# Three-layer graph neural network over 12500 nodes and 400000 edges

A Trainium2 kernel in raw Bass, and a series of changes to it. Each change is traced through the code, then its result is given.

Programs for sync, gpsimd, vector, scalar and tensor run side by side and are ordered by semaphores; `link` also makes Vector wait for its own previous instruction. Pool gathers 25 windows of packed edges into `win`, and Vector and Scalar split them, five windows at a time, into `row_key`, `col_key` and `weight` in the shared `arena`. The Tensor engine transposes each of the 25 tiles into the PSUM banks of `key_bank`, from which Scalar (`keep_mains`) and Vector (`keep_overs`) copy the two halves into `keys`. A build loop of 49 trips turns `keys` into one-hot operands, multiplies them into edge counts and stores these in `counts_dram`. The layers then load the counts through a four-slot ring and multiply them with the messages, while a verdict chooses whether a general edge-by-edge path runs as well.

## The inputs

The reference program's inputs, by name, type and shape:

~~~text
x: float32 [12500, 64]
src: int32 [400000]
dst: int32 [400000]
L0_gnn_W1: float32 [3, 64, 64]
L0_gnn_b1: float32 [3, 64]
L0_gnn_W2: float32 [3, 64, 64]
L0_gnn_b2: float32 [3, 64]
L0_gnn_Wf: float32 [64, 64]
L0_gnn_bf: float32 [64]
~~~

## The kernel

This version passes the check below. Parts that the changes do not touch are left out, as marked.

~~~python
from contextlib import ExitStack
import numpy as np
import concourse.bass as bass
from concourse import mybir
from concourse.alu_op_type import AluOpType as ALU
F32, F16, F8 = mybir.dt.float32, mybir.dt.float16, mybir.dt.float8e4
I32, U16, U8 = mybir.dt.int32, mybir.dt.uint16, mybir.dt.uint8
ACT = mybir.ActivationFunctionType
AX = mybir.AxisListType
ds = bass.ds
P = 128
N, D, L, E = 12500, 64, 3, 400000
KT = -(-N // P)
NP = KT * P
TAIL = N - (KT - 1) * P
GN = 4
HALF = NP // 2
HALF_T = KT // 2
HI = P // GN
LO = HALF // HI
TG = P // GN
MAIN, OVER = 128, 64
WIN = MAIN + OVER
GRAN = 16
ROWS = E // GRAN
FAN = 128
TOP = -(-ROWS // FAN)
LAST_START = ROWS - WIN // GRAN
WT = -(-KT * TG // P)
KG = 5
PAIRS = TG // 2
TRIO = 3
WAVE = 4
MAINS = 2 * WAVE
WKEYS = WAVE * TRIO
BATCH = 2
KINDS = 3
KEYS = KINDS * PAIRS * TRIO
NIBBLE = 16
COUNT_UNIT = 2.0 ** -9
LO_BITS = 9
PK = 100
PC = E // PK
ROUND = 12582912.0
BIG = 1 << 24
HOTS = 4
PSLOTS = 3
BUILD = KT // 2
TB = PAIRS // BATCH
IB = 2 * TB
TW = PAIRS // WAVE
IW = 2 * TW
WB = WAVE // BATCH
KEEP_LAG = 2
WITH = LO + 2
NB = 448
SBB = 4
SBC = NB * SBB
SBH = SBC // 2
SBT = SBC // P
SB = NP // SBC
CK = 7
CH = KT // CK
RING = 4
WIDE = 2
SLOT_LOADS = [len(range(s, CH, RING)) for s in range(RING)]
ORDER = [c for c in range(CH) if c % SB < SB - 1] + [SB - 1, CH - 1]
EARLY = CH - 2
EARLY_PEAKS = 2 * (SB - 1)
SCALED = 2.0 ** 10
SCALED_LIMIT = 2.0 ** 15
EPS = 1e-5
LN_SUM_TO_MEAN = 1.0 / D
def gnn_kernel(nc, x, src, dst, W1, b1, W2, b2, Wf, bf, out):
    ctx = ExitStack()
    with ctx:
        def sb(name, shape, dt):
            return ctx.enter_context(nc.sbuf_tensor(name, shape, dt))
        def sem(name):
            return ctx.enter_context(nc.semaphore(name))
        def scratch(name, shape, dt):
            return nc.dram_tensor(name, shape, dt, kind="Internal").ap()
# ... lines 83 to 120 left out
        ARENA = 95232
        arena = sb("arena", [P, ARENA], U8)
        def view(at, shape, dt, rows=P):
            size = {F32: 4, I32: 4, F16: 2, U8: 1}[dt]
            n = size * int(np.prod(shape))
            assert at % 4 == 0 and at + n <= ARENA
            v = arena[0:rows, at:at + n].bitcast(dt)
            if len(shape) == 2:
                v = v.rearrange("p (a b) -> p a b", a=shape[0])
            if len(shape) == 3:
                v = v.rearrange("p (a b c) -> p a b c", a=shape[0], b=shape[1])
            return v, at + n
        dst_t, at = view(0, [PC], I32, PK)
        src_t, at = view(at, [PC], I32, PK)
        pa, at = view(at, [PC], F32, PK)
        pb, at = view(at, [PC], F32, PK)
        pc, at = view(at, [PC], I32, PK)
        firsts, at = view(at, [ROWS // PK], I32, PK)
        first_i, at = view(at, [TOP], I32, 1)
        first_f, at = view(at, [TOP], F32, 1)
        keys, at = view(0, [KINDS, 4 * WT, KEYS // KINDS], F16)
        win, end = view(at, [WT, WIN], I32)
        win_row, end = view(end, [KG, WIN], I32)
        win_rowf = win_row.bitcast(F32)
        fan = hT[:, 0:WT * FAN].bitcast(I32).rearrange("p (t f) -> p t f", f=FAN)
        compare = hT[:, 0:WT * TOP].rearrange("p (t f) -> p t f", f=TOP)
        compare_fan = hT[:, WT * FAN:2 * WT * FAN].rearrange("p (t f) -> p t f", f=FAN)
        col_key, end = view(ARENA - 2 * KINDS * WT * 2 * P, [WT, 2 * P], F16)
        row_key, end = view(end, [WT, 2 * P], F16)
        weight, end = view(end, [WT, 2 * P], F16)
        assert end <= ARENA
        hot_c, at = view(at, [HOTS, WKEYS, WITH], F16)
        hot_r, at = view(at, [HOTS, WKEYS, P], F16)
        stage, at = view(at, [2 * TG, LO], U8)
        key_now = sb("key_now", [P, 2, KEYS, 2], F16)
        over_weight = sb("over_weight", [P, 2, TW, WAVE], F32)
        hS = sb("hS", [D, 2 * P], F32)
# ... lines 158 to 180 left out
        e_srcf, at = view(at, [1], F32)
        e_seen, at = view(at, [1], F32)
        e_msg, at = view(at, [D], F32)
        e_agg, at = view(at, [D], F32)
        e_diag, at = view(at, [P], F32)
        e_same, at = view(at, [P], F32)
        e_before, at = view(at, [P], F32)
        below, at = view(at, [P], F32)
        ps = ctx.enter_context(nc.psum_tensor("ps", [P, 8, 512], F32))
        s = {n: sem(n) for n in (
            "dst_loaded", "src_loaded", "x_loaded", "weights_loaded", "constants_made", "pad_made", "x_padded",
            "firsts_made", "firsts_stored", "tops_loaded", "tops_cast", "tops_spread",
            "packed_made", "packed_stored", "rows_found", "fans_gathered", "starts_found",
            "vector_chain", "variance_made", "root_made", "h0_made", "h0_stored", "h0_turned", "h0_kept", "h_zeroed",
            "quotients_made", "x_centred", "squares_made", "columns_found", "columns_kept",
            "keys_made", "keys_turned", "mains_kept", "overs_kept", "keys_copied", "overs_copied", "rows_made", "hots_made", "overs_weighted", "inverses_made", "batch_multiplied", "batch_kept",
            "counts_stored_0", "counts_stored_1",
            "h_copied", "hidden0_done", "hidden0_kept", "message0_done", "message_kept",
            "peak_found", "peak_made", "peak_shared", "scale_made", "upper_made", "parts_made",
            "counts_unpacked", "counts_used", "sums_done", "sums_read", "u_done", "u_kept", "h_done", "h_kept", "h_saved",
            "v_done", "v_kept", "m_done", "m_kept", "x_again", "out_done", "out_made", "out_read", "out_stored",
            "good_made", "good_shared", "verdict",
        )}
        gs = {n: sem("general_" + n) for n in (
            "tensor", "scalar", "vector", "loaded", "stored", "zeros_made", "agg_cleared", "below_made")}
        es = [{n: sem(f"edges_{n}_{l}") for n in (
            "dst_loaded", "src_loaded", "messages", "sums", "vector", "tensor", "added")} for l in range(L)]
        windows_gathered = [sem(f"windows_gathered_{n}") for n in range(WT // KG)]
        counts_loaded = [sem(f"counts_loaded_{r}") for r in range(RING)]
        counts_stored = [s["counts_stored_0"], s["counts_stored_1"]]
        chain = [0]
        def link(ins, eng):
            chain[0] += 1
            ins.then_inc(s["vector_chain"], 1)
            eng.wait_ge(s["vector_chain"], chain[0])
        passed = {e: sem(f"waits_passed_{e}") for e in ("sync", "scalar", "tensor", "gpsimd")}
        def wait_alone(eng, semaphore, value):
            eng.wait_ge(semaphore, value)
            if not isinstance(value, int):
                eng.sem_inc(passed[{"SP": "sync", "Activation": "scalar", "PE": "tensor", "Pool": "gpsimd"}[eng.engine.name]], 1)
        TILE_SIGNALS = {"tensor": [3] + [6] * (L - 1) + [4], "scalar": [2] + [4] * (L - 1) + [3],
                        "vector": [2] + [3] * (L - 1) + [3], "loaded": [16] + [32] * (L - 1) + [48],
                        "stored": [16] + [32] * (L - 1) + [16]}
        EDGE_CHUNKS = E // P
        def tiles_before(kind, l, t):
            each = TILE_SIGNALS[kind]
            return t * each[l + 1] + KT * sum(each[:l + 1])
        def general(eng, tile, edges):
            eng.wait_ge(s["verdict"], 1)
            fine = eng.value_load(good_i[0:1, 0:1], min_val=0, max_val=1)
            with eng.If(fine < 1):
                for l in range(-1, L):
                    if tile is not None:
                        with eng.Fori(0, KT - 1) as i:
                            tile(l, i)
                        tile(l, KT - 1)
                    if edges is not None and l < L - 1:
                        edges(l + 1)
        def key_bank(n):
            banks = ps[:, 4 + 2 * (n % 2):6 + 2 * (n % 2), :].rearrange("p two n -> p (two n)").bitcast(F16).rearrange(
                "p (two n) -> p two n", two=2)
            return banks[:, :, 0:KINDS * P].rearrange("p two (j g) -> p two j g", g=P)
        def key_rows(n):
            return keys[:, :, 4 * n:4 * n + 4, :].rearrange("p j k (b c) -> p j (k b) c", c=WKEYS)
        block = ctx.enter_context(nc.Block())
        @block.sync
        def _(sp):
            sp.dma_start(dst_t, dst.rearrange("(p c) -> p c", p=PK)).then_inc(s["dst_loaded"], 16)
            sp.dma_start(src_t, src.rearrange("(p c) -> p c", p=PK)).then_inc(s["src_loaded"], 16)
            weights = [(W1s[0:D], W1.rearrange("l k m -> k l m")), (W1s[D:P], W1.rearrange("l k m -> k l m")),
                       (W2s[:], W2.rearrange("l k m -> k l m")), (Wfs[:], Wf), (b1s[:], b1.rearrange("l d -> d l")),
                       (b2s[:], b2.rearrange("l d -> d l")),
                       (b2row[:], b2.rearrange("l d -> (l d)").partition_broadcast(P)), (bfrow[:], bf.partition_broadcast(P))]
            for to, frm in weights:
# ... lines 255 to 263 left out
            with nc.allow_non_contiguous_dma(reason="one number of each row"):
                sp.dma_start(first_i, firsts_dram.rearrange("(p r f) -> p r f", p=1, f=FAN)[:, :, 0]).then_inc(
                    s["tops_loaded"], 16)
            sp.wait_ge(s["packed_made"], 1)
            sp.dma_start(packed_dram.rearrange("(p c) -> p c", p=PK), pc).then_inc(s["packed_stored"], 16)
            sp.wait_ge(s["h0_made"], 1)
            sp.dma_start(h0_dram.rearrange("(k p) d -> p k d", p=P), msg[:]).then_inc(s["h0_stored"], 16)
            with sp.Fori(0, BUILD) as i:
                for u in range(2):
                    wait_alone(sp, s["batch_kept"], i * IB + (u + 1) * TB)
                    sp.dma_start(counts_dram[ds(i * 2 + u, 1)].rearrange("k g p n -> p (k g) n"),
                                 stage[:, u * TG:(u + 1) * TG, :]).then_inc(counts_stored[u], 16)
            sp.wait_ge(counts_stored[0], 16 * BUILD)
            sp.wait_ge(counts_stored[1], 16 * BUILD)
            sp.wait_ge(s["keys_copied"], 2 * (BUILD + 1))
            sp.wait_ge(s["overs_copied"], 2 * (BUILD + 1))
            def load_stretch(sbase, l, first):
                g = sbase + l * SB
                for c in range(CH):
                    r = c % RING
                    if c >= RING:
                        wait_alone(sp, s["counts_unpacked"], g * CH + (c - RING + 1))
                    elif not first:
                        before = max(k for k in range(CH) if k % RING == r)
                        wait_alone(sp, s["counts_unpacked"], g * CH + (before + 1 - CH))
                    sp.dma_start(ring[:, r, :].rearrange("p (k n) -> p k n", k=CK),
                                 counts_rows[ORDER[c]][:, :, ds(sbase * SBH, SBH)]).then_inc(counts_loaded[r], 16)
            def load_x(sbase):
                for w in range(2):
                    sp.dma_start(x_t[:, 7 * w:7 * w + 7, :],
                                 x[ds((sbase - 1) * SBH + w * HALF, SBH), :].rearrange("(k p) d -> p k d", p=P)).then_inc(
                        s["x_again"], 16)
# ... lines 296 to 338 left out
            def edges(l):
                sp.wait_ge(gs["stored"], tiles_before("stored", l, 0))
                sp.wait_ge(gs["zeros_made"], 1)
                sp.dma_start(agg_dram.rearrange("(k p) d -> p k d", p=P), msg[:]).then_inc(gs["agg_cleared"], 16)
                sp.wait_ge(gs["agg_cleared"], 16 * (l + 1))
                with sp.Fori(0, EDGE_CHUNKS) as c:
                    sp.dma_start(e_dst, dst[ds(c * P, P)].unsqueeze(1)).then_inc(es[l]["dst_loaded"], 16)
                    sp.dma_start(e_src, src[ds(c * P, P)].unsqueeze(1)).then_inc(es[l]["src_loaded"], 16)
                    wait_alone(sp, es[l]["added"], c * 16 + 16)
            general(sp, tile, edges)
        @block.gpsimd
        def _(pool):
# ... lines 351 to 360 left out
            pool.wait_ge(s["constants_made"], 5)
            nc.gpsimd.tensor_copy(ident16[:], ident[:]).then_inc(s["constants_made"], 1)
            pool.wait_ge(s["constants_made"], 6)
            pool.wait_ge(s["tops_loaded"], 16)
# ... lines 365 to 368 left out
            pool.dma_start(msg[0:TAIL, KT - 1, :], x[(KT - 1) * P:N, :]).then_inc(s["x_loaded"], 16)
            pool.wait_ge(s["rows_found"], 1)
            pool.wait_ge(s["firsts_stored"], 32)
            for t in range(WT):
                pool.indirect_dma_start(fan[:, t, :], None, firsts_dram.rearrange("(r f) -> r f", f=FAN),
                                        bass.IndirectOffsetOnAxis(ap=row_i[:, t:t + 1], axis=0)).then_inc(
                    s["fans_gathered"], 16)
            pool.wait_ge(s["starts_found"], 1)
            pool.wait_ge(s["packed_stored"], 16)
            for t in range(WT):
                pool.indirect_dma_start(win[:, t, :], None, packed_dram.rearrange("(r f) -> r f", f=GRAN),
                                        bass.IndirectOffsetOnAxis(ap=start_i[:, t:t + 1], axis=0)).then_inc(
                    windows_gathered[t // KG], 16)
            nc.gpsimd.memset(hT[D:P, :], 0.0).then_inc(s["h_zeroed"], 1)
            pool.wait_ge(s["h_zeroed"], 1)
            pool.wait_ge(s["h0_kept"], -(-KT // 4))
            pool.wait_ge(s["mains_kept"], WT)
            pool.wait_ge(s["overs_kept"], WT)
            def copy_keys(i, u, first):
                if not first:
                    pool.wait_ge(s["hots_made"], ((i - 1) * 2 + u + 1) * TW)
                tile_keys = keys[:, :, ds(i * 2 + u, 1), :].rearrange("p j a k -> p j (a k)")
                nc.gpsimd.tensor_copy(
                    key_now[:, u, :, :].rearrange("p (j k) two -> p j k two", j=KINDS),
                    tile_keys.unsqueeze(3).to_broadcast([P, KINDS, KEYS // KINDS, 2])).then_inc(
                    s["keys_copied"], 1)
                if not first:
                    pool.wait_ge(s["overs_weighted"], ((i - 1) * 2 + u + 1) * TB)
                weights = tile_keys[:, 2, :].rearrange("p (b c) -> p b c", c=WKEYS)[:, :, MAINS:WKEYS]
                nc.gpsimd.tensor_copy(over_weight[:, u, :, :], weights).then_inc(s["overs_copied"], 1)
            def prepare(i, first):
                if not first:
                    pool.wait_ge(s["hidden0_done"], i)
                nc.gpsimd.tensor_copy(hS[:], hT[0:D, ds(i * 2 * P, 2 * P)]).then_inc(s["h_copied"], 1)
                for q in range(IW):
                    u, slot = q // TW, q % HOTS
                    if q % TW == 0:
                        wait_alone(pool, s["keys_copied"], i * 2 + u + 1)
                    if not first or q >= HOTS:
                        wait_alone(pool, s["batch_multiplied"], i * IB + (q - HOTS + 1) * WB)
# ... lines 409 to 419 left out
            def share_peak(l):
                pool.wait_ge(s["peak_made"], l + 1)
                nc.gpsimd.partition_all_reduce(scal[:, l, 1:2], scal[:, l, 0:1], P, bass.bass_isa.ReduceOp.max).then_inc(
                    s["peak_shared"], 1)
            def save_h(l, i):
                pool.wait_ge(s["h_kept"], (i + l * SB) * SBB + SBB)
                for w in range(2):
                    nc.gpsimd.tensor_copy(hT[0:D, ds(i * SBH + w * HALF, SBH)], hN[:, w * SBH:(w + 1) * SBH]).then_inc(
                        s["h_saved"], 1)
# ... lines 429 to 437 left out
            def edges(l):
                if l == 0:
                    nc.gpsimd.affine_select(out=below, in_=ones[:], compare_op=ALU.is_gt, fill=0.0, base=0,
                                            pattern=[[-1, P]], channel_multiplier=1).then_inc(gs["below_made"], 1)
                with pool.Fori(0, EDGE_CHUNKS) as c:
                    wait_alone(pool, es[l]["dst_loaded"], c * 16 + 16)
                    pool.indirect_dma_start(e_msg, None, m_dram, bass.IndirectOffsetOnAxis(ap=e_dst, axis=0)).then_inc(
                        es[l]["messages"], 16)
                    wait_alone(pool, es[l]["src_loaded"], c * 16 + 16)
                    pool.indirect_dma_start(e_agg, None, agg_dram, bass.IndirectOffsetOnAxis(ap=e_src, axis=0)).then_inc(
                        es[l]["sums"], 16)
                    wait_alone(pool, es[l]["vector"], c * 7 + 7)
                    pool.indirect_dma_start(agg_dram, bass.IndirectOffsetOnAxis(ap=e_to, axis=0), e_agg, None,
                                            bounds_check=NP - 1, oob_is_err=False).then_inc(es[l]["added"], 16)
            general(pool, None, edges)
        @block.vector
        def _(dve):
# ... lines 455 to 467 left out
            link(v.tensor_scalar(row[:], cnt[:], -1.0, 0.0, ALU.add, ALU.max), dve)
            v.tensor_copy(row_i[:], row[:]).then_inc(s["rows_found"], 1)
            dve.wait_ge(s["quotients_made"], 1)
            link(v.tensor_scalar(pb, pa, ROUND, ROUND, ALU.add, ALU.subtract), dve)
# ... lines 472 to 475 left out
            link(v.tensor_scalar(dst_t, pa, float(1 << LO_BITS), None, ALU.mult), dve)
            v.tensor_tensor(pc, dst_t, pc, ALU.bitwise_or).then_inc(s["packed_made"], 1)
            dve.wait_ge(s["fans_gathered"], 16 * WT)
            nodes = node[:].unsqueeze(2).to_broadcast([P, WT, FAN])
            link(v.tensor_tensor(compare_fan, fan, nodes, ALU.is_lt), dve)
            link(v.tensor_reduce(cnt[:], compare_fan, AX.X, ALU.add), dve)
            link(v.tensor_scalar(cnt[:], cnt[:], -1.0, 0.0, ALU.add, ALU.max), dve)
            link(v.scalar_tensor_tensor(row[:], row[:], float(FAN), cnt[:], ALU.mult, ALU.add), dve)
            v.tensor_scalar(start_i[:], row[:], float(LAST_START), None, ALU.min).then_inc(s["starts_found"], 1)
            dve.wait_ge(s["x_loaded"], 32)
            sq = parts[:].rearrange("p k c -> p (k c)").bitcast(F32).rearrange("p (k d) -> p k d", d=D)
            mean, var, inv, tmp = (stat[:, j, :] for j in range(4))
            def wide(a):
                return a.unsqueeze(2).to_broadcast([P, KT, D])
# ... lines 490 to 492 left out
            dve.wait_ge(s["squares_made"], 1)
            link(v.tensor_reduce(var, sq, AX.X, ALU.add), dve)
            v.tensor_scalar(var, var, LN_SUM_TO_MEAN, EPS, ALU.mult, ALU.add).then_inc(s["variance_made"], 1)
            dve.wait_ge(s["root_made"], 1)
            link(v.reciprocal(inv, inv), dve)
            link(v.tensor_tensor(tmp, inv, inv, ALU.mult), dve)
            link(v.tensor_tensor(tmp, tmp, var, ALU.mult), dve)
            link(v.tensor_scalar(tmp, tmp, -0.5, 1.5, ALU.mult, ALU.add), dve)
            link(v.tensor_tensor(inv, inv, tmp, ALU.mult), dve)
            v.scalar_tensor_tensor(msg[:], msg[:], 0.0, wide(inv), ALU.max, ALU.mult).then_inc(s["h0_made"], 1)
            def make_keys(n):
                t = slice(n * KG, (n + 1) * KG)
                dve.wait_ge(windows_gathered[n], 16 * KG)
                link(v.tensor_scalar(win_row, win[:, t, :], LO_BITS, None, ALU.arith_shift_right), dve)
                link(v.tensor_scalar(win[:, t, :], win[:, t, :], (1 << LO_BITS) - 1, None, ALU.bitwise_and), dve)
                v.tensor_scalar(weight[:, t, 0:WIN], win[:, t, :], float(1 << (LO_BITS - 1)), NIBBLE - 1.0, ALU.is_ge,
                                ALU.mult)
                link(v.tensor_tensor(win_rowf, win_row,
                                     node_hi[:, t].unsqueeze(2).to_broadcast([P, KG, WIN]), ALU.subtract), dve)
                v.tensor_scalar(win[:, t, :], win[:, t, :], (1 << (LO_BITS - 1)) - 1, None, ALU.bitwise_and).then_inc(
                    s["columns_found"], 1)
                link(v.tensor_scalar(weight[:, t, 0:WIN], weight[:, t, 0:WIN], 1.0, None, ALU.add), dve)
                link(v.tensor_scalar(row_key[:, t, 0:WIN], win_rowf, float(P), -1.0, ALU.min, ALU.max), dve)
                v.tensor_copy(row_key[:, t, WIN:2 * P], row_key[:, t, MAIN:WIN])
                v.tensor_copy(weight[:, t, WIN:2 * P], weight[:, t, MAIN:WIN]).then_inc(s["keys_made"], 1)
            def keep_overs(n):
                dve.wait_ge(s["keys_turned"], n + 1)
                over = key_bank(n)[:, 1, :, :].rearrange("p j (b pair two) -> p j b pair two", pair=WAVE, two=2)
                to = key_rows(n)[:, :, :, MAINS:WKEYS]
                v.tensor_copy(to[0:OVER], over[0:OVER, :, :, :, 0])
                v.tensor_copy(to[OVER:P], over[OVER:P, :, :, :, 1]).then_inc(s["overs_kept"], 1)
            for n in range(WT // KG):
                make_keys(n)
                for m in range((n - 1) * KG if n else 0, n * KG):
                    keep_overs(m)
            for m in range(WT - KG, WT):
                keep_overs(m)
            dve.wait_ge(s["overs_kept"], WT)
            def hot_tile(i, first):
                def compare_keys(out, width, key):
                    v_shape = [P, WKEYS, width // 2, 2]
                    return v.tensor_tensor(
                        out.rearrange("p c (m two) -> p c m two", two=2),
                        iota[:, 0:width].rearrange("p (m two) -> p m two", two=2).unsqueeze(1).to_broadcast(v_shape),
                        key.unsqueeze(2).to_broadcast(v_shape), ALU.is_equal)
                v_shape = [P, MAINS, P // 2, 2]
                for q in range(IW):
                    u, slot = q // TW, q % HOTS
                    if q % TW == 0:
                        dve.wait_ge(s["keys_copied"], i * 2 + u + 1)
                    if not first or q >= HOTS:
                        dve.wait_ge(s["batch_multiplied"], i * IB + (q - HOTS + 1) * WB)
# ... lines 545 to 555 left out
                    if q == 6:
                        dve.wait_ge(s["message_kept"], i + 1)
                        v.tensor_reduce(peak[:, ds(i, 1)], msg[:, ds(i * 2, 2), :].rearrange("p k d -> p (k d)"), AX.X,
                                        ALU.max, apply_absolute_value=True).then_inc(s["peak_found"], 1)
            dve.wait_ge(s["h0_stored"], 16)
            hot_tile(0, True)
            with dve.Fori(1, BUILD) as i:
                hot_tile(i, False)
            def judge():
                v.tensor_reduce(good[:, 0:1], row_edges, AX.XY, ALU.add)
                link(v.tensor_reduce(good[:, 1:2], row_edges, AX.XY, ALU.max), dve)
                link(v.tensor_scalar(good[:, 1:2], good[:, 1:2], NIBBLE - 1.0, None, ALU.is_le), dve)
            def find_peak(l, found, peaks):
                dve.wait_ge(s["peak_found"], found)
                v.tensor_reduce(scal[:, l, 0:1], peak[:, 0:peaks], AX.X, ALU.max).then_inc(s["peak_made"], 1)
            def make_scale(l):
                c = [scal[:, l, j:j + 1] for j in range(8)]
                dve.wait_ge(s["peak_shared"], l + 1)
                link(v.tensor_scalar(c[2], c[1], 2.0 ** -100, None, ALU.max), dve)
                link(v.tensor_scalar(c[3].bitcast(I32), c[2].bitcast(I32), 0x7F800000, None, ALU.bitwise_and), dve)
                link(v.reciprocal(c[4], c[3]), dve)
                link(v.tensor_scalar(c[6], c[3], 1.0 / SCALED / COUNT_UNIT, None, ALU.mult), dve)
                v.tensor_scalar(c[5], c[4], SCALED, None, ALU.mult).then_inc(s["scale_made"], 1)
            def lower_parts(l, n):
                t = slice(ORDER[n] * CK, (ORDER[n] + 1) * CK)
                dve.wait_ge(s["scale_made"], l + 1)
                dve.wait_ge(s["upper_made"], l * CH + n + 1)
                v.scalar_tensor_tensor(parts[:, t, D:P], msg[:, t, :], scal[:, l, 5:6], parts[:, t, 0:D], ALU.mult,
                                       ALU.subtract).then_inc(s["parts_made"], 1)
            def check_scale(l):
                dve.wait_ge(s["peak_found"], BUILD + l * 2 * SB)
                link(v.tensor_reduce(fits[:, l, 0:1], peak[:, EARLY_PEAKS:2 * SB], AX.X, ALU.max), dve)
                link(v.tensor_scalar(fits[:, l, 1:2], fits[:, l, 0:1], scal[:, l, 5:6], SCALED_LIMIT, ALU.mult, ALU.is_le), dve)
# ... lines 589 to 602 left out
            def read_sums(l, i):
                g = i + l * SB
                for b in range(SBB):
                    dve.wait_ge(s["sums_done"], g * SBB + b + 1)
                    if l and b == 0:
                        dve.wait_ge(s["h_saved"], 2 * l * SB)
                    cols = slice(b * NB, (b + 1) * NB)
                    v.scalar_tensor_tensor(zP[:, cols], ps[:, b, 0:NB], scal[:, l, 6:7],
                                           hT[:, ds(i * SBH + b // 2 * HALF + b % 2 * NB, NB)], ALU.mult,
                                           ALU.add).then_inc(s["sums_read"], 1)
            def finish(l, i, w):
# ... lines 614 to 616 left out
                if l < L - 1:
# ... lines 618 to 621 left out
                    v.tensor_reduce(peak[:, ds(i * 2 + w, 1)], msg[:, t, :].rearrange("p k d -> p (k d)"), AX.X,
                                    ALU.max, apply_absolute_value=True).then_inc(s["peak_found"], 1)
                else:
                    t = slice(7 * w, 7 * w + 7)
# ... lines 626 to 631 left out
                    v.tensor_tensor(out_t[:, t, :], out_t[:, t, :], x_t[:, t, :], ALU.add).then_inc(s["out_made"], 1)
            def stretch(l, i, before, last=False):
                if before:
                    read_sums(*before)
# ... lines 636 to 652 left out
                if last and l < L - 1:
                    lower_parts(l + 1, EARLY - 1)
            dve.wait_ge(counts_stored[0], 16 * BUILD)
            dve.wait_ge(counts_stored[1], 16 * BUILD)
            dve.wait_ge(s["keys_copied"], 2 * (BUILD + 1))
            dve.wait_ge(s["overs_copied"], 2 * (BUILD + 1))
            find_peak(0, BUILD, BUILD)
            unpack(0, 0, 0, 0)
# ... lines 661 to 699 left out
            def edges(l):
                with dve.Fori(0, EDGE_CHUNKS) as c:
                    dve.wait_ge(es[l]["src_loaded"], c * 16 + 16)
                    v.tensor_copy(e_srcf, e_src).then_inc(es[l]["vector"], 1)
                    dve.wait_ge(es[l]["vector"], c * 7 + 1)
                    v.tensor_scalar(e_diag, ident[:], e_srcf, None, ALU.mult).then_inc(es[l]["vector"], 1)
                    dve.wait_ge(es[l]["tensor"], c * 2 + 1)
                    v.tensor_scalar(e_same, ps[:, 6, 0:P], e_srcf, None, ALU.is_equal).then_inc(es[l]["vector"], 1)
                    dve.wait_ge(es[l]["vector"], c * 7 + 3)
                    dve.wait_ge(gs["below_made"], 1)
                    v.tensor_tensor(e_before, e_same, below, ALU.mult).then_inc(es[l]["vector"], 1)
                    dve.wait_ge(es[l]["vector"], c * 7 + 4)
                    v.tensor_reduce(e_seen, e_before, AX.X, ALU.add).then_inc(es[l]["vector"], 1)
                    dve.wait_ge(es[l]["vector"], c * 7 + 5)
                    v.scalar_tensor_tensor(e_to, e_seen, 65536.0, e_srcf, ALU.mult, ALU.add).then_inc(
                        es[l]["vector"], 1)
                    dve.wait_ge(es[l]["tensor"], c * 2 + 2)
                    dve.wait_ge(es[l]["sums"], c * 16 + 16)
                    v.tensor_tensor(e_agg, e_agg, ps[:, 7, 0:D], ALU.add).then_inc(es[l]["vector"], 1)
            general(dve, tile, edges)
        @block.scalar
        def _(act):
            a = nc.scalar
            act.wait_ge(s["src_loaded"], 16)
            a.activation(pa, src_t, ACT.Copy, scale=1.0 / LO, bias=-0.5 + 1.0 / 1024).then_inc(s["quotients_made"], 1)
            act.wait_ge(s["x_centred"], 1)
            a.activation(parts[:].rearrange("p k c -> p (k c)").bitcast(F32).rearrange("p (k d) -> p k d", d=D), msg[:],
                         ACT.Square).then_inc(s["squares_made"], 1)
            act.wait_ge(s["variance_made"], 1)
            a.activation(stat[:, 2, :], stat[:, 1, :], ACT.Sqrt).then_inc(s["root_made"], 1)
            def keep_mains(n):
                act.wait_ge(s["keys_turned"], n + 1)
                a.copy(key_rows(n)[:, :, :, 0:MAINS],
                       key_bank(n)[:, 0, :, :].rearrange("p j (b c) -> p j b c", c=MAINS)).then_inc(s["mains_kept"], 1)
            turns = -(-KT // 4)
            for n in range(turns):
                w = min(4, KT - 4 * n) * P
                act.wait_ge(s["h0_turned"], n + 1)
                a.copy(hT[0:D, n * 4 * P:n * 4 * P + w], ps[0:D, 2 + n % 2, 0:w]).then_inc(s["h0_kept"], 1)
                if n % KG == 1:
                    m = n // KG
                    t = slice(m * KG, (m + 1) * KG)
                    act.wait_ge(s["columns_found"], m + 1)
                    a.copy(col_key[:, t, 0:WIN], win[:, t, :])
                    a.copy(col_key[:, t, WIN:2 * P], win[:, t, MAIN:WIN]).then_inc(s["columns_kept"], 1)
                if n >= KG:
                    keep_mains(n - KG)
            for n in range(turns - KG, WT):
                keep_mains(n)
            act.wait_ge(s["weights_loaded"], 16 * 8)
            def weight_overs(i, q):
                slot = q // WB % HOTS
                if q % TB == 0:
                    wait_alone(act, s["overs_copied"], i * 2 + q // TB + 1)
                if q % WB == 0:
                    wait_alone(act, s["rows_made"], i * IW + q // WB + 1)
                for n in range(q % WB * BATCH, (q % WB + 1) * BATCH):
                    rows = hot_r[:, slot, MAINS + n, :]
                    last = a.activation(rows, rows, ACT.Copy, scale=over_weight[:, q // TB, q // WB % TW, n:n + 1])
                last.then_inc(s["overs_weighted"], 1)
            def keep_batch(i, q, first):
                slot = q % PSLOTS
                if q % TB == 0 and not first:
                    act.wait_ge(counts_stored[q // TB], i * 16)
                wait_alone(act, s["batch_multiplied"], i * IB + q + 1)
                g = q * 2 * BATCH
                banks = ps[:, 2 * slot:2 * slot + 2, 0:BATCH * WITH].rearrange("p k (pair n) -> p k pair n", n=WITH)
                a.activation(stage[:, g:g + 2 * BATCH, :].rearrange("p (pair k) n -> p k pair n", k=2),
                             banks[:, :, :, 0:LO], ACT.Copy)
                a.activation(row_edges[:, ds(i * IB + q, 1), :].rearrange("p a (pair k) -> p k (a pair)", k=2),
                             banks[:, :, :, LO], ACT.Copy).then_inc(s["batch_kept"], 1)
            def keep_tile(i, first):
                for q in range(IB):
# ... lines 773 to 806 left out
            def upper_parts(l, n):
                t = slice(ORDER[n] * CK, (ORDER[n] + 1) * CK)
                if l:
                    last = l * SB - 1
                    if n < CH - 1:
                        act.wait_ge(s["counts_used"], last * (CH - 1) + n + 1)
                    else:
                        act.wait_ge(s["sums_done"], (last + 1) * SBB)
                    if n >= EARLY:
                        act.wait_ge(s["m_kept"], last * 2 + n - EARLY + 1)
                a.activation(parts[:, t, 0:D], msg[:, t, :], ACT.Copy, scale=scal[:, l, 5:6]).then_inc(s["upper_made"], 1)
            act.wait_ge(s["message_kept"], BUILD)
            act.wait_ge(s["scale_made"], 1)
            for n in range(CH):
# ... lines 821 to 833 left out
            def tile(l, i):
# ... lines 835 to 843 left out
                if l < L - 1:
                    act.wait_ge(gs["tensor"], pe_before + (2 if l == -1 else 5))
                    a.activation(vT_g, ps[0:D, 4, 0:P], relu, bias=b1s[:, l + 1:l + 2]).then_inc(gs["scalar"], 1)
            general(act, tile, None)
        @block.tensor
        def _(pe):
            t = nc.tensor
            pe.wait_ge(s["constants_made"], 6)
            pe.wait_ge(s["tops_cast"], 1)
            t.matmul(ps[:, 0, 0:TOP], ones[0:1, :], first_f, start=True, stop=True).then_inc(s["tops_spread"], 1)
            pe.wait_ge(s["h0_made"], 1)
            turns = -(-KT // 4)
            def turn_keys(n):
                pe.wait_ge(s["keys_made"], n // KG + 1)
                pe.wait_ge(s["columns_kept"], n // KG + 1)
                if n >= 2:
                    pe.wait_ge(s["mains_kept"], n - 1)
                    pe.wait_ge(s["overs_kept"], n - 1)
                for j, key in enumerate((row_key, col_key, weight)):
                    for k in range(2):
                        last = t.transpose(key_bank(n)[:, k, j, :], key[:, n, k * P:(k + 1) * P], ident16[:])
                last.then_inc(s["keys_turned"], 1)
            for n in range(turns):
                if n >= 2:
                    pe.wait_ge(s["h0_kept"], n - 1)
                for j in range(min(4, KT - 4 * n)):
                    last = t.transpose(ps[0:D, 2 + n % 2, j * P:(j + 1) * P], msg[:, 4 * n + j, :], ident[:])
                last.then_inc(s["h0_turned"], 1)
                if n >= KG:
                    turn_keys(n - KG)
            for n in range(turns - KG, WT):
                turn_keys(n)
            pe.wait_ge(s["weights_loaded"], 16 * 8)
            pe.wait_ge(s["h0_kept"], -(-KT // 4))
            pe.wait_ge(s["mains_kept"], WT)
            pe.wait_ge(s["overs_kept"], WT)
            def multiply_tile(i, first):
                for q in range(IB):
# ... lines 882 to 891 left out
                    for n in range(2 * BATCH):
# ... lines 893 to 897 left out
                        last = t.matmul(prod, hot_r[half, hot, over, :], hot_c[half, hot, over, 0:LO + 1], start=False,
                                        stop=True)
                    last.then_inc(s["batch_multiplied"], 1)
                    if q == 1:
                        wait_alone(pe, s["h_copied"], i + 1)
# ... lines 903 to 906 left out
                    if q == 4:
# ... lines 908 to 910 left out
                        for k in range(2):
                            last = t.matmul(ps[:, 7, k * D:(k + 1) * D], uS[:, k * P:(k + 1) * P], W2s[:, 0, :],
                                            start=True, stop=True)
                        last.then_inc(s["message0_done"], 1)
            multiply_tile(0, True)
            with pe.Fori(1, BUILD) as i:
                multiply_tile(i, False)
            def mlp_stage(l, i, n):
# ... lines 919 to 942 left out
                else:
# ... lines 944 to 950 left out
                    for k in range(7):
                        c = (7 * w + k) * P
                        last = t.matmul(ps[:, 6 + w, k * D:(k + 1) * D], frm[:, c:c + P], weights, start=True, stop=True)
                    last.then_inc(s["m_done"], 1)
            def multiply_stretch(l, i, before):
                g = i + l * SB
                for c in range(CH):
# ... lines 958 to 960 left out
                    for k in range(CK):
                        start, stop = c == 0 and k == 0, c == CH - 1 and k == CK - 1
                        for b in range(SBB):
# ... lines 964 to 968 left out
                            if stop:
                                last.then_inc(s["sums_done"], 1)
                    if c < CH - 1:
                        last.then_inc(s["counts_used"], 1)
                    if before:
                        mlp_stage(*before, c)
# ... lines 975 to 1000 left out
            def edges(l):
                with pe.Fori(0, EDGE_CHUNKS) as c:
                    wait_alone(pe, es[l]["vector"], c * 7 + 2)
                    t.matmul(ps[:, 6, 0:P], ones[:], e_diag, start=True, stop=True).then_inc(es[l]["tensor"], 1)
                    wait_alone(pe, es[l]["vector"], c * 7 + 3)
                    wait_alone(pe, es[l]["messages"], c * 16 + 16)
                    t.matmul(ps[:, 7, 0:D], e_same, e_msg, start=True, stop=True).then_inc(es[l]["tensor"], 1)
            general(pe, tile, edges)
_INS = ["x", "src", "dst", "L0_gnn_W1", "L0_gnn_b1", "L0_gnn_W2", "L0_gnn_b2", "L0_gnn_Wf", "L0_gnn_bf"]
def kernel(**inputs):
# ... lines 1011 to 1016 left out
    for name in _INS:
        a = _np.ascontiguousarray(inputs[name])
        arrays[f"in_{name}_dram"] = a
        args.append(nc.dram_tensor(f"in_{name}_dram", a.shape, _mybir.dt.from_np(a.dtype), kind="ExternalInput").ap())
    args.append(nc.dram_tensor("out_dram", (N, D), _mybir.dt.float32, kind="ExternalOutput").ap())
# ... lines 1022 to 1025 left out
~~~

## The check

Each version is built for the chip and then run in the instruction-level simulator with its race detector on. The run must end, and the outputs must be finite and agree with the reference within bounds. A version can fail by a data race (a PSUM bank conflict among them), a semaphore race, a deadlock, NaN or inf, wrong values, a read of memory that it has not written, or a refusal by the build. The simulator fills memory that was never written with NaN and refuses most reads of bytes that still belong to an earlier tile.

## Change 1, to the kernel above

This one passes the check and is taken as given; some later changes start from it.

~~~diff
--- before.py
+++ after.py
@@ -190,7 +190,7 @@
         s = {n: sem(n) for n in (
             "dst_loaded", "src_loaded", "x_loaded", "weights_loaded", "constants_made", "pad_made", "x_padded",
             "firsts_made", "firsts_stored", "tops_loaded", "tops_cast", "tops_spread",
-            "packed_made", "packed_stored", "rows_found", "fans_gathered", "starts_found",
+            "packed_made", "packed_stored", "rows_found", "fans_gathered", "starts_found", "windows_gathered",
             "vector_chain", "variance_made", "root_made", "h0_made", "h0_stored", "h0_turned", "h0_kept", "h_zeroed",
             "quotients_made", "x_centred", "squares_made", "columns_found", "columns_kept",
             "keys_made", "keys_turned", "mains_kept", "overs_kept", "keys_copied", "overs_copied", "rows_made", "hots_made", "overs_weighted", "inverses_made", "batch_multiplied", "batch_kept",
~~~

## Change 2, to the kernel above

~~~diff
--- before.py
+++ after.py
@@ -237,7 +237,8 @@
                     if edges is not None and l < L - 1:
                         edges(l + 1)
         def key_bank(n):
-            banks = ps[:, 4 + 2 * (n % 2):6 + 2 * (n % 2), :].rearrange("p two n -> p (two n)").bitcast(F16).rearrange(
+            at = (0, 4, 6)[n % 3]
+            banks = ps[:, at:at + 2, :].rearrange("p two n -> p (two n)").bitcast(F16).rearrange(
                 "p (two n) -> p two n", two=2)
             return banks[:, :, 0:KINDS * P].rearrange("p two (j g) -> p two j g", g=P)
         def key_rows(n):
~~~

The change makes key_bank rotate over three pairs of PSUM banks, starting at 0, 4 and 6, in place of two pairs. Two things are to be checked: whether the tops_spread product in ps[:, 0, 0:TOP] has been read before turn_keys(0) writes there, and whether the unchanged mains_kept and overs_kept waits in turn_keys cover the last readers of the pair that key_bank(n) returns.

The matmul that signals tops_spread writes `ps[:, 0, 0:TOP]`, 196 fp32 or 784 bytes of bank 0, and `key_bank(0)` now puts 768 bytes there. The product serves the search for `row`: Vector takes `row` from `cnt` and signals rows_found, Pool waits for that to gather `fan`, Vector waits for fans_gathered and signals starts_found, Pool then gathers `win`, and make_keys(0) works on `win` and signals keys_made. `pe.wait_ge(s["keys_made"], n // KG + 1)` opens turn_keys(0), so its writes stand at the end of that chain and the product has been used.

The starts run 0, 4, 6, 0, so tile n reuses the pair of tile n - 3; tiles 0, 1 and 2 take three different pairs. keep_mains and keep_overs each add one per tile, in tile order. `pe.wait_ge(s["mains_kept"], n - 1)` and its overs_kept twin therefore mean that tiles 0 to n - 2 have been read, which includes n - 3. Before multiply_tile, both counts must reach WT, 25. Every reader of a reused pair is covered.

Verdict: it passes the check.

Result: the version passed the check.

## Change 3, on top of change 1

~~~diff
--- before.py
+++ after.py
@@ -140,7 +140,7 @@
         first_f, at = view(at, [TOP], F32, 1)
         keys, at = view(0, [KINDS, 4 * WT, KEYS // KINDS], F16)
         win, end = view(at, [WT, WIN], I32)
-        win_row, end = view(end, [KG, WIN], I32)
+        win_row, end = view(end, [WT, WIN], I32)
         win_rowf = win_row.bitcast(F32)
         fan = hT[:, 0:WT * FAN].bitcast(I32).rearrange("p (t f) -> p t f", f=FAN)
         compare = hT[:, 0:WT * TOP].rearrange("p (t f) -> p t f", f=TOP)
@@ -205,7 +205,6 @@
             "tensor", "scalar", "vector", "loaded", "stored", "zeros_made", "agg_cleared", "below_made")}
         es = [{n: sem(f"edges_{n}_{l}") for n in (
             "dst_loaded", "src_loaded", "messages", "sums", "vector", "tensor", "added")} for l in range(L)]
-        windows_gathered = [sem(f"windows_gathered_{n}") for n in range(WT // KG)]
         counts_loaded = [sem(f"counts_loaded_{r}") for r in range(RING)]
         counts_stored = [s["counts_stored_0"], s["counts_stored_1"]]
         chain = [0]
@@ -237,9 +236,7 @@
                     if edges is not None and l < L - 1:
                         edges(l + 1)
         def key_bank(n):
-            banks = ps[:, 4 + 2 * (n % 2):6 + 2 * (n % 2), :].rearrange("p two n -> p (two n)").bitcast(F16).rearrange(
-                "p (two n) -> p two n", two=2)
-            return banks[:, :, 0:KINDS * P].rearrange("p two (j g) -> p two j g", g=P)
+            return ps[:, 4 + n % 4, 0:KINDS * P].bitcast(F16).rearrange("p (j two g) -> p j two g", two=2, g=P)
         def key_rows(n):
             return keys[:, :, 4 * n:4 * n + 4, :].rearrange("p j k (b c) -> p j (k b) c", c=WKEYS)
         block = ctx.enter_context(nc.Block())
@@ -378,7 +375,7 @@
             for t in range(WT):
                 pool.indirect_dma_start(win[:, t, :], None, packed_dram.rearrange("(r f) -> r f", f=GRAN),
                                         bass.IndirectOffsetOnAxis(ap=start_i[:, t:t + 1], axis=0)).then_inc(
-                    windows_gathered[t // KG], 16)
+                    s["windows_gathered"], 16)
             nc.gpsimd.memset(hT[D:P, :], 0.0).then_inc(s["h_zeroed"], 1)
             pool.wait_ge(s["h_zeroed"], 1)
             pool.wait_ge(s["h0_kept"], -(-KT // 4))
@@ -502,22 +499,22 @@
             v.scalar_tensor_tensor(msg[:], msg[:], 0.0, wide(inv), ALU.max, ALU.mult).then_inc(s["h0_made"], 1)
             def make_keys(n):
                 t = slice(n * KG, (n + 1) * KG)
-                dve.wait_ge(windows_gathered[n], 16 * KG)
-                link(v.tensor_scalar(win_row, win[:, t, :], LO_BITS, None, ALU.arith_shift_right), dve)
+                dve.wait_ge(s["windows_gathered"], 16 * (n + 1) * KG)
+                link(v.tensor_scalar(win_row[:, t, :], win[:, t, :], LO_BITS, None, ALU.arith_shift_right), dve)
                 link(v.tensor_scalar(win[:, t, :], win[:, t, :], (1 << LO_BITS) - 1, None, ALU.bitwise_and), dve)
                 v.tensor_scalar(weight[:, t, 0:WIN], win[:, t, :], float(1 << (LO_BITS - 1)), NIBBLE - 1.0, ALU.is_ge,
                                 ALU.mult)
-                link(v.tensor_tensor(win_rowf, win_row,
+                link(v.tensor_tensor(win_rowf[:, t, :], win_row[:, t, :],
                                      node_hi[:, t].unsqueeze(2).to_broadcast([P, KG, WIN]), ALU.subtract), dve)
                 v.tensor_scalar(win[:, t, :], win[:, t, :], (1 << (LO_BITS - 1)) - 1, None, ALU.bitwise_and).then_inc(
                     s["columns_found"], 1)
                 link(v.tensor_scalar(weight[:, t, 0:WIN], weight[:, t, 0:WIN], 1.0, None, ALU.add), dve)
-                link(v.tensor_scalar(row_key[:, t, 0:WIN], win_rowf, float(P), -1.0, ALU.min, ALU.max), dve)
+                link(v.tensor_scalar(row_key[:, t, 0:WIN], win_rowf[:, t, :], float(P), -1.0, ALU.min, ALU.max), dve)
                 v.tensor_copy(row_key[:, t, WIN:2 * P], row_key[:, t, MAIN:WIN])
                 v.tensor_copy(weight[:, t, WIN:2 * P], weight[:, t, MAIN:WIN]).then_inc(s["keys_made"], 1)
             def keep_overs(n):
                 dve.wait_ge(s["keys_turned"], n + 1)
-                over = key_bank(n)[:, 1, :, :].rearrange("p j (b pair two) -> p j b pair two", pair=WAVE, two=2)
+                over = key_bank(n)[:, :, 1, :].rearrange("p j (b pair two) -> p j b pair two", pair=WAVE, two=2)
                 to = key_rows(n)[:, :, :, MAINS:WKEYS]
                 v.tensor_copy(to[0:OVER], over[0:OVER, :, :, :, 0])
                 v.tensor_copy(to[OVER:P], over[OVER:P, :, :, :, 1]).then_inc(s["overs_kept"], 1)
@@ -730,7 +727,7 @@
             def keep_mains(n):
                 act.wait_ge(s["keys_turned"], n + 1)
                 a.copy(key_rows(n)[:, :, :, 0:MAINS],
-                       key_bank(n)[:, 0, :, :].rearrange("p j (b c) -> p j b c", c=MAINS)).then_inc(s["mains_kept"], 1)
+                       key_bank(n)[:, :, 0, :].rearrange("p j (b c) -> p j b c", c=MAINS)).then_inc(s["mains_kept"], 1)
             turns = -(-KT // 4)
             for n in range(turns):
                 w = min(4, KT - 4 * n) * P
@@ -856,12 +853,12 @@
             def turn_keys(n):
                 pe.wait_ge(s["keys_made"], n // KG + 1)
                 pe.wait_ge(s["columns_kept"], n // KG + 1)
-                if n >= 2:
-                    pe.wait_ge(s["mains_kept"], n - 1)
-                    pe.wait_ge(s["overs_kept"], n - 1)
+                if n >= 4:
+                    pe.wait_ge(s["mains_kept"], n - 3)
+                    pe.wait_ge(s["overs_kept"], n - 3)
                 for j, key in enumerate((row_key, col_key, weight)):
                     for k in range(2):
-                        last = t.transpose(key_bank(n)[:, k, j, :], key[:, n, k * P:(k + 1) * P], ident16[:])
+                        last = t.transpose(key_bank(n)[:, j, k, :], key[:, n, k * P:(k + 1) * P], ident16[:])
                 last.then_inc(s["keys_turned"], 1)
             for n in range(turns):
                 if n >= 2:
~~~

The change gives win_row a slice for every window, counts all window gathers on one semaphore, and packs each key_bank into one of four PSUM banks. Two things are to be checked: whether s["windows_gathered"] reaching 16 * (n + 1) * KG proves that the gathers make_keys(n) reads have landed, and whether the larger win_row keeps clear of arena bytes that col_key, row_key and weight still need.

Pool issues 25 gathers into `win` with no wait between them, each adding 16 to `s["windows_gathered"]`, 400 in all. make_keys(0) waits for 80 and then reads windows 0 to 4. The Trainium skill's DMA page says that on the GpSimd path all 16 engines post their own +1 and nothing orders the engines against each other. Let 15 engines finish five gathers, 75 counts, and the last engine four, 79; one engine's post for window 5 makes 80 while part of window 4 is still missing. The count does not prove the data, and Vector may shift stale words.

`win_row` now spans bytes 48000 to 67200, while `col_key` starts at 56832. make_keys(2) writes up to 59520, over tile 5 of `col_key` at 59392, which turn_keys(5) needs; keep_overs(4) has proved only tiles 0 to 4 turned. keep_mains and keep_overs also read one bank unordered. Both faults are real, but lie behind make_keys(0)'s opening wait, which is met first and is the semaphore race.

Verdict: it fails with a semaphore race.

Result: the version failed with a semaphore race.

~~~text
SemaphoreRace: DVE (I-1324) waits for semaphore $117 windows_gathered >= 80, which can be met by Pool (I-860) (incremented it to 16), Pool (I-863) (incremented it to 32), Pool (I-866) (incremented it to 48), Pool (I-869) (incremented it to 64), Pool (I-872) (incremented it to 80) and also by Pool (I-920) (incremented it to 336), Pool (I-923) (incremented it to 352), Pool (I-926) (incremented it to 368), Pool (I-929) (incremented it to 384), Pool (I-932) (incremented it to 400): on hardware the wait may pass after either.
~~~

## Change 4, on top of change 1

~~~diff
--- before.py
+++ after.py
@@ -140,7 +140,7 @@
         first_f, at = view(at, [TOP], F32, 1)
         keys, at = view(0, [KINDS, 4 * WT, KEYS // KINDS], F16)
         win, end = view(at, [WT, WIN], I32)
-        win_row, end = view(end, [KG, WIN], I32)
+        win_row, end = view(end, [WT, WIN], I32)
         win_rowf = win_row.bitcast(F32)
         fan = hT[:, 0:WT * FAN].bitcast(I32).rearrange("p (t f) -> p t f", f=FAN)
         compare = hT[:, 0:WT * TOP].rearrange("p (t f) -> p t f", f=TOP)
@@ -205,7 +205,6 @@
             "tensor", "scalar", "vector", "loaded", "stored", "zeros_made", "agg_cleared", "below_made")}
         es = [{n: sem(f"edges_{n}_{l}") for n in (
             "dst_loaded", "src_loaded", "messages", "sums", "vector", "tensor", "added")} for l in range(L)]
-        windows_gathered = [sem(f"windows_gathered_{n}") for n in range(WT // KG)]
         counts_loaded = [sem(f"counts_loaded_{r}") for r in range(RING)]
         counts_stored = [s["counts_stored_0"], s["counts_stored_1"]]
         chain = [0]
@@ -237,9 +236,7 @@
                     if edges is not None and l < L - 1:
                         edges(l + 1)
         def key_bank(n):
-            banks = ps[:, 4 + 2 * (n % 2):6 + 2 * (n % 2), :].rearrange("p two n -> p (two n)").bitcast(F16).rearrange(
-                "p (two n) -> p two n", two=2)
-            return banks[:, :, 0:KINDS * P].rearrange("p two (j g) -> p two j g", g=P)
+            return ps[:, 4 + n % 4, 0:KINDS * P].bitcast(F16).rearrange("p (j two g) -> p j two g", two=2, g=P)
         def key_rows(n):
             return keys[:, :, 4 * n:4 * n + 4, :].rearrange("p j k (b c) -> p j (k b) c", c=WKEYS)
         block = ctx.enter_context(nc.Block())
@@ -275,8 +272,6 @@
                                  stage[:, u * TG:(u + 1) * TG, :]).then_inc(counts_stored[u], 16)
             sp.wait_ge(counts_stored[0], 16 * BUILD)
             sp.wait_ge(counts_stored[1], 16 * BUILD)
-            sp.wait_ge(s["keys_copied"], 2 * (BUILD + 1))
-            sp.wait_ge(s["overs_copied"], 2 * (BUILD + 1))
             def load_stretch(sbase, l, first):
                 g = sbase + l * SB
                 for c in range(CH):
@@ -378,7 +373,7 @@
             for t in range(WT):
                 pool.indirect_dma_start(win[:, t, :], None, packed_dram.rearrange("(r f) -> r f", f=GRAN),
                                         bass.IndirectOffsetOnAxis(ap=start_i[:, t:t + 1], axis=0)).then_inc(
-                    windows_gathered[t // KG], 16)
+                    s["windows_gathered"], 16)
             nc.gpsimd.memset(hT[D:P, :], 0.0).then_inc(s["h_zeroed"], 1)
             pool.wait_ge(s["h_zeroed"], 1)
             pool.wait_ge(s["h0_kept"], -(-KT // 4))
@@ -502,22 +497,22 @@
             v.scalar_tensor_tensor(msg[:], msg[:], 0.0, wide(inv), ALU.max, ALU.mult).then_inc(s["h0_made"], 1)
             def make_keys(n):
                 t = slice(n * KG, (n + 1) * KG)
-                dve.wait_ge(windows_gathered[n], 16 * KG)
-                link(v.tensor_scalar(win_row, win[:, t, :], LO_BITS, None, ALU.arith_shift_right), dve)
+                dve.wait_ge(s["windows_gathered"], 16 * (n + 1) * KG)
+                link(v.tensor_scalar(win_row[:, t, :], win[:, t, :], LO_BITS, None, ALU.arith_shift_right), dve)
                 link(v.tensor_scalar(win[:, t, :], win[:, t, :], (1 << LO_BITS) - 1, None, ALU.bitwise_and), dve)
                 v.tensor_scalar(weight[:, t, 0:WIN], win[:, t, :], float(1 << (LO_BITS - 1)), NIBBLE - 1.0, ALU.is_ge,
                                 ALU.mult)
-                link(v.tensor_tensor(win_rowf, win_row,
+                link(v.tensor_tensor(win_rowf[:, t, :], win_row[:, t, :],
                                      node_hi[:, t].unsqueeze(2).to_broadcast([P, KG, WIN]), ALU.subtract), dve)
                 v.tensor_scalar(win[:, t, :], win[:, t, :], (1 << (LO_BITS - 1)) - 1, None, ALU.bitwise_and).then_inc(
                     s["columns_found"], 1)
                 link(v.tensor_scalar(weight[:, t, 0:WIN], weight[:, t, 0:WIN], 1.0, None, ALU.add), dve)
-                link(v.tensor_scalar(row_key[:, t, 0:WIN], win_rowf, float(P), -1.0, ALU.min, ALU.max), dve)
+                link(v.tensor_scalar(row_key[:, t, 0:WIN], win_rowf[:, t, :], float(P), -1.0, ALU.min, ALU.max), dve)
                 v.tensor_copy(row_key[:, t, WIN:2 * P], row_key[:, t, MAIN:WIN])
                 v.tensor_copy(weight[:, t, WIN:2 * P], weight[:, t, MAIN:WIN]).then_inc(s["keys_made"], 1)
             def keep_overs(n):
                 dve.wait_ge(s["keys_turned"], n + 1)
-                over = key_bank(n)[:, 1, :, :].rearrange("p j (b pair two) -> p j b pair two", pair=WAVE, two=2)
+                over = key_bank(n)[:, :, 1, :].rearrange("p j (b pair two) -> p j b pair two", pair=WAVE, two=2)
                 to = key_rows(n)[:, :, :, MAINS:WKEYS]
                 v.tensor_copy(to[0:OVER], over[0:OVER, :, :, :, 0])
                 v.tensor_copy(to[OVER:P], over[OVER:P, :, :, :, 1]).then_inc(s["overs_kept"], 1)
@@ -730,7 +725,7 @@
             def keep_mains(n):
                 act.wait_ge(s["keys_turned"], n + 1)
                 a.copy(key_rows(n)[:, :, :, 0:MAINS],
-                       key_bank(n)[:, 0, :, :].rearrange("p j (b c) -> p j b c", c=MAINS)).then_inc(s["mains_kept"], 1)
+                       key_bank(n)[:, :, 0, :].rearrange("p j (b c) -> p j b c", c=MAINS)).then_inc(s["mains_kept"], 1)
             turns = -(-KT // 4)
             for n in range(turns):
                 w = min(4, KT - 4 * n) * P
@@ -856,12 +851,12 @@
             def turn_keys(n):
                 pe.wait_ge(s["keys_made"], n // KG + 1)
                 pe.wait_ge(s["columns_kept"], n // KG + 1)
-                if n >= 2:
-                    pe.wait_ge(s["mains_kept"], n - 1)
-                    pe.wait_ge(s["overs_kept"], n - 1)
+                if n >= 4:
+                    pe.wait_ge(s["mains_kept"], n - 3)
+                    pe.wait_ge(s["overs_kept"], n - 3)
                 for j, key in enumerate((row_key, col_key, weight)):
                     for k in range(2):
-                        last = t.transpose(key_bank(n)[:, k, j, :], key[:, n, k * P:(k + 1) * P], ident16[:])
+                        last = t.transpose(key_bank(n)[:, j, k, :], key[:, n, k * P:(k + 1) * P], ident16[:])
                 last.then_inc(s["keys_turned"], 1)
             for n in range(turns):
                 if n >= 2:
~~~

The change enlarges win_row to all windows, counts their gathers on one semaphore, uses four single-bank key_bank slots, and drops sync's keys_copied and overs_copied waits before load_stretch. Two things are to be checked: whether the larger win_row keeps clear of arena bytes that col_key, row_key and weight still need, and whether the remaining counts_stored waits order copy_keys' last reads of keys before load_stretch's writes to ring.

`win` ends at byte 48000, so 25 windows of `win_row` reach 67200, and `col_key` starts at 56832. make_keys(2) writes up to 59520, over tile 5 of `col_key` at 59392, while the preceding keep_overs calls prove only tiles 0 to 4 turned. That place fails, yet only from make_keys(2) on.

The last build trip, i = 48, waits for at most 98 keys_copied, while the removed wait asked for 100. The stores behind `counts_stored` thus leave the last copy of `keys`, the one that brings keys_copied to 100, unordered against load_stretch, a gap that opens after the build.

Ahead of both stands make_keys(0). Pool issues 25 gathers back to back on `s["windows_gathered"]`, 16 counts each, and Vector waits for 80. By the Trainium skill's DMA page, each of 16 independent engines posts its own +1. Fifteen engines with five gathers done give 75, the last with four gives 79, and one post for window 5 makes 80 while window 4 is incomplete. The wait can pass on the wrong gathers: a semaphore race before either other place.

Verdict: it fails with a semaphore race.

Result: the version failed with a semaphore race.

~~~text
SemaphoreRace: DVE (I-1322) waits for semaphore $117 windows_gathered >= 80, which can be met by Pool (I-858) (incremented it to 16), Pool (I-861) (incremented it to 32), Pool (I-864) (incremented it to 48), Pool (I-867) (incremented it to 64), Pool (I-870) (incremented it to 80) and also by Pool (I-918) (incremented it to 336), Pool (I-921) (incremented it to 352), Pool (I-924) (incremented it to 368), Pool (I-927) (incremented it to 384), Pool (I-930) (incremented it to 400): on hardware the wait may pass after either.
~~~
